# A change to a kernel

A Trainium2 kernel in raw Bass. Each change is traced through the code before it is run; then its result is given, and at the end why.

## The inputs

From the reference program:

~~~python
kernel_name = 'mk_decoder_preln_d4_seqx_r8_a053f0'
~~~

The reference program's inputs, by name, type and shape:

~~~text
x: float32 [8, 256, 128]
ctx_768: float32 [8, 256, 96]
L0_attn_Wq: float32 [128, 128]
L0_attn_Wk: float32 [128, 128]
L0_attn_Wv: float32 [128, 128]
L0_attn_rel_table: float32 [255, 16]
L0_attn_gamma: float32 [128]
L0_attn_beta: float32 [128]
L0_xattn_Wq: float32 [128, 1024]
L0_xattn_Wk: float32 [96, 1024]
L0_xattn_Wv: float32 [96, 1024]
L0_xattn_Wo: float32 [1024, 128]
L0_xattn_bo: float32 [128]
L0_ffn_gate_w: float32 [8, 128]
L0_ffn_gate_b: float32 [8]
L0_ffn_w1: float32 [8, 128, 512]
L0_ffn_b1: float32 [8, 512]
L0_ffn_w2: float32 [8, 512, 128]
L0_ffn_b2: float32 [8, 128]
L1_attn_w: float32 [128, 512]
L1_attn_u: float32 [128, 512]
L1_attn_bias: float32 [512]
L1_xattn_Wq: float32 [128, 512]
L1_xattn_Wk: float32 [96, 512]
L1_xattn_Wv: float32 [96, 512]
L1_xattn_Wout: float32 [512, 128]
L1_xattn_bout: float32 [128]
L1_ffn_gate_w: float32 [8, 128]
L1_ffn_w1: float32 [8, 128, 128]
L1_ffn_b1: float32 [8, 128]
L1_ffn_w2: float32 [8, 128, 128]
L1_ffn_b2: float32 [8, 128]
L1_ffn_w3: float32 [8, 128, 128]
L1_ffn_b3: float32 [8, 128]
L1_ffn_sw1: float32 [256, 128]
L1_ffn_sw2: float32 [256, 128]
L1_ffn_sw3: float32 [128, 256]
L2_attn_Wq: float32 [128, 128]
L2_attn_Wk: float32 [128, 128]
L2_attn_Wv: float32 [128, 128]
L2_attn_Wo: float32 [128, 128]
L2_attn_bo: float32 [128]
L2_xattn_Wq: float32 [128, 128]
L2_xattn_bq: float32 [128]
L2_xattn_Wk: float32 [96, 128]
L2_xattn_bk: float32 [128]
L2_xattn_Wv: float32 [96, 128]
L2_xattn_bv: float32 [128]
L2_xattn_Wo: float32 [128, 128]
L2_xattn_bo: float32 [128]
L2_ffn_router_w: float32 [16, 128]
L2_ffn_bias: float32 [16]
L2_ffn_gate_w: float32 [16, 128, 128]
L2_ffn_up_w: float32 [16, 128, 128]
L2_ffn_down_w: float32 [16, 128, 128]
L2_ffn_sh_gate_w: float32 [128, 256]
L2_ffn_sh_up_w: float32 [128, 256]
L2_ffn_sh_down_w: float32 [256, 128]
L3_attn_Wq: float32 [128, 128]
L3_attn_bq: float32 [128]
L3_attn_Wk: float32 [128, 128]
L3_attn_bk: float32 [128]
L3_attn_Wv: float32 [128, 128]
L3_attn_bv: float32 [128]
L3_attn_Wp: float32 [128, 128]
L3_attn_bp: float32 [128]
L3_xattn_w_q: float32 [128, 1024]
L3_xattn_w_k: float32 [96, 1024]
L3_xattn_w_v: float32 [96, 1024]
L3_xattn_w_o: float32 [1024, 128]
L3_xattn_b_o: float32 [128]
L3_ffn_gate_W: float32 [8, 128]
L3_ffn_W_gate: float32 [8, 512, 128]
L3_ffn_W_up: float32 [8, 512, 128]
L3_ffn_W_down: float32 [8, 128, 512]
~~~

## The kernel

This version passes the check below. Parts that the changes do not touch are left out, as marked.

~~~python
from contextlib import ExitStack
import numpy as np
import concourse.bass as bass
from concourse import mybir
F32 = mybir.dt.float32
BF16 = mybir.dt.bfloat16
F16 = mybir.dt.float16
ALU = mybir.AluOpType
ACT = mybir.ActivationFunctionType
AX = mybir.AxisListType
P = 128
B, S, D, CD = 8, 256, 128, 96
T = S // P
NT = B * T
TOK = B * S
LN_EPS = 1e-5
REL_ROWS = 255
MASKED = -1e30
SINK_ITERS, SINK_EPS = 20, 0.05
SINK_RUNS = [5, 5, 5, 4]
CLAMP = 10000.0
FLT_MIN = float(np.finfo(np.float32).tiny)
ATT = {
# ... lines 24 to 30 left out
FFN = {
# ... lines 32 to 35 left out
LAYERS = ["L0a", "L0x", "L0f", "L1a", "L1x", "L1f", "L2a", "L2x", "L2f", "L3a", "L3x", "L3f"]
HALO = 32
PADS = S + 2 * HALO
ROWS = {}
# ... lines 40 to 44 left out
ROWS_W = _at
WIDE = {}
# ... lines 47 to 50 left out
WIDE_W = _at
COLS = {}
# ... lines 53 to 56 left out
COLS_W = _at
WEIGHTS = {}
def _place(layer, region, parts):
    at = 0
    for name, cols, rows in parts:
        WEIGHTS[f"{layer}_{name}"] = (region, at, cols, rows)
        at += cols
# ... lines 64 to 67 left out
_place("L3a", "wL3a", [("wqkv", 384, 128), ("wp", 128, 128)])
_place("L1x", "wL1x", [("wq", 512, 128), ("wk", 512, CD), ("wv", 512, CD), ("wo", 512, 128)])
for _l in ("L0x", "L3x"):
    _place(_l, "wB", [("wq", 1024, 128), ("wk", 1024, CD), ("wv", 1024, CD), ("wo", 1024, 128)])
_place("L1f", "wB", [("w1", 1024, 128), ("w2", 1024, 128), ("w3", 1024, 128),
                     ("sg", 256, 128), ("su", 256, 128), ("sd", 256, 128)])
_place("L0f", "wA", [("up", 4096, 128), ("down", 4096, 128)])
_place("L2f", "wA", [("gate", 2304, 128), ("up", 2304, 128), ("down", 2304, 128)])
_place("L3f", "wA", [("gate", 4096, 128), ("up", 4096, 128), ("down", 4096, 128)])
GATES = {"L0f": (0, 8), "L1f": (8, 8), "L2f": (16, 16), "L3f": (32, 8)}
REGION_W = {"wL0a": 384, "wL1a": 1024, "wL2a": 512, "wL2x": 512, "wL3a": 512, "wL1x": 2048,
            "wB": 4096, "wA": 12288}
FREED_BY = {"L1f": "L0x", "L3x": "L1f", "L2f": "L0f", "L3f": "L2f"}
AHEAD = 4
RING = 8
LATE = ("wo", "tail")
BIAS_CHUNKS = 8
HALVES = 8
def side_schedule():
    sched = {}
    def put(layer, step, item):
        if item[0] == "tail" and layer == LAYERS[-1]:
            return
        sched.setdefault((layer, step), []).append(item)
    for b in range(B):
        put("init", b, ("tail", b))
    for layer in LAYERS:
        if layer in ATT:
            a = ATT[layer]
            U = a["H"]
            if layer == "L2x":
                put(layer, -3, ("nan",))
            for b in range(B):
                if a["dh"] == 64:
                    J = a["H"] // 2
                    for p in range(J):
                        put(layer, b * J + p - AHEAD, ("qk", b, p))
# ... lines 105 to 129 left out
        elif layer in FFN:
            put(layer, -2, ("gate",))
            E = len(FFN[layer]["chunks"])
# ... lines 133 to 161 left out
def build(nc, d, out):
    sched, order, bank_of, behind = side_schedule()
    last_block = LAYERS[-1]
    def before(layer):
        i = LAYERS.index(layer)
        return "init" if i == 0 else LAYERS[i - 1]
# ... lines 168 to 195 left out
    N_VAR = B * (1 + len([l for l in LAYERS if l != "L3f"]) + ("L0a" in LAYERS))
    PER_VAR = 2 if last_block == "L0a" else 1
# ... lines 198 to 208 left out
    with ExitStack() as ctx:
        def sb(name, shape, dt=F32):
            return ctx.enter_context(nc.sbuf_tensor(name, shape, dt))
        def sem(name):
            return ctx.enter_context(nc.semaphore(name))
        psS = [ctx.enter_context(nc.psum_tensor(f"psS{i}", [P, 512], F32)) for i in range(2)]
        psT = [ctx.enter_context(nc.psum_tensor(f"psT{i}", [P, 512], F32)) for i in range(2)]
        psO = [ctx.enter_context(nc.psum_tensor(f"psO{i}", [P, 512], F32)) for i in range(2)]
        psM = [ctx.enter_context(nc.psum_tensor(f"psM{i}", [P, 512], F32)) for i in range(2)]
        psH = [psS[0], psS[1], psT[0], psT[1]]
        x = sb("x", [P, NT, D])
        xTs = sb("xTs", [P, 2, TOK])
# ... lines 221 to 230 left out
        W = {r: sb(r, [P, w]) for r, w in REGION_W.items()}
        gw = sb("gw", [P, 40])
        bias_parts = sb("bias_parts", [P, ROWS_W], BF16)
        bias_raw = W["wA"][:, REGION_W["wA"] - 4096:REGION_W["wA"] - 4096 + ROWS_W]
        wide = sb("wide", [P, WIDE_W])
        cols = sb("cols", [P, COLS_W])
        ident = sb("ident", [P, P])
        ones = sb("ones", [P, P])
        onesb = sb("onesb", [P, P], BF16)
        identb = sb("identb", [P, P], BF16)
        band = sb("band", [P, 2, 192], BF16)
        relT = o_sb
        hmask = sb("hmask", [P, 16])
        inv_keys = sb("inv_keys", [P, P])
        nanmask = sb("nanmask", [P, 1], mybir.dt.int32)
        quadmask = sb("quadmask", [P, 4])
        low = sb("low", [P, 1])
        crest = sb("crest", [P, 2, 2, 2])
        floor_ = sb("floor", [P, 2, 2, 2])
        tri = sb("tri", [P, 16, 16])
        mhalf = sb("mhalf", [P, 2])
        rsum = sb("rsum", [P, 2, 32])
        rrec = sb("rrec", [P, 32])
        peak = sb("peak", [P, 2, 2])
        total = sb("total", [P, 4, 2])
        share = sb("share", [P, 4, 2])
        stats = sb("stats", [P, T, 6])
        mv = sb("mv", [P, T, 2])
        ve = sb("ve", [P, T])
        rstd = sb("rstd", [P, T])
        xn = sb("xn", [P, T, D])
        lg = sb("lg", [P, NT, 16])
        wexp = sb("wexp", [P, NT, 16])
        nanf = sb("nanf", [P, 8])
        rel_rows = hT[:, 0, :, :]
        v_all = hT[:, :, :, :].rearrange("p a c n -> p (a c n)").rearrange("p (b k n) -> p b k n", b=B, k=2)
        rel_out = oT[:, :].rearrange("p (t h b d) -> p t h b d", t=T, h=16, b=B)
# ... lines 268 to 282 left out
        def q_pair(g):
            return qz[:, 512 * (g % RING):512 * (g % RING) + 256]
        def k_pair(g):
            return qz[:, 512 * (g % RING) + 256:512 * (g % RING) + 512]
        def v_pair(g):
            return v_sb[:, 256 * (g % RING):256 * (g % RING) + 256]
        def out_pair(b, p):
            return (oT[:, :], k_sb)[b % 2][:, 256 * p:256 * p + 256]
        def v_wide(layer, b):
            n = 2048 if layer == "L2a" else 1024
            at = 640 + (0 if layer == "L2a" else n * (b % 2))
            return kv[:, at:at + n].rearrange("p (c h d) -> p c h d", h=16, d=32)
        def v_mean(b):
            return kv[:, 3712 + 128 * (b % 2):3840 + 128 * (b % 2)]
        def q_small(b):
            return sg[:, b % 2, :]
        def k_of(layer, b):
            return kv[:, PADS * (b % 2):PADS * (b % 2) + (PADS if layer == "L2a" else S)]
        def q_masked(b, r):
            return qz[:, 1024 * (b % 2) + 256 * r:1024 * (b % 2) + 256 * r + 256]
        def prob_of(n, h):
            return prob[:, h, :] if n % 2 == 0 else qz[:, 2048 + 512 * h:2560 + 512 * h]
        def turned(h):
            return probT[:, h, :] if h < 2 else kv[:, 2688 + 512 * (h - 2):3200 + 512 * (h - 2)]
        def out_turned(n):
            return o_sb[:, n % 2, 256:512]
        def half_banks(m):
            return ((psS[0], psS[1]), (psO[1], psM[1]))[m % 2]
        def rel_bias(r, kt):
            return qz[:, 2048 * (r % 2) + 1024 * kt:2048 * (r % 2) + 1024 * kt + 1024]
        def h_state(b):
            return qz[:, 1536 + 256 * (b % 2):1792 + 256 * (b % 2)]
# ... lines 315 to 337 left out
        s_half_exp = sem("s_half_exp")
        s_half_clip = sem("s_half_clip")
        s_half_tr0 = sem("s_half_tr0")
        s_half_tr1 = sem("s_half_tr1")
        s_half_t0 = sem("s_half_t0")
        s_half_t1 = sem("s_half_t1")
        s_quad_pv = sem("s_quad_pv")
# ... lines 345 to 395 left out
        def w(layer, name):
            region, at, n, r = WEIGHTS[f"{layer}_{name}"]
            return W[region][0:r, at:at + n]
        def xT(layer):
            return xTs[:, LAYERS.index(layer) % 2, :]
        def wide_of(name):
            at, n = WIDE[name]
            return wide[:, at:at + n]
        def all_done(eng, layer):
            eng.wait_ge(s_side_done, moved[(before(layer), ("tail", B - 1))])
        def n_loads(layer):
            return 16 * sum(1 for k in WEIGHTS if k.startswith(layer + "_"))
        block = ctx.enter_context(nc.Block())
        @block.sync
        def _(sp):
# ... lines 411 to 416 left out
            for l in LAYERS:
# ... lines 418 to 423 left out
                if l == "L0a":
# ... lines 425 to 433 left out
                    for part in (0, 64, 96):
                        sp.dma_start(bias_raw[part:part + 1, :], d["rows"]).then_inc(s_load["bias"], 16)
            for l in LAYERS:
                if l not in FREED_BY:
# ... lines 438 to 453 left out
        def _(pool):
            g = g_ = nc.gpsimd
            step = [0]
            def link(ins):
                step[0] += 1
                ins.then_inc(s_const, 1)
                pool.wait_ge(s_const, step[0])
# ... lines 461 to 485 left out
            link(g.tensor_tensor(quadmask[:, :], quadmask[:, :], first[:, :, 3], ALU.add))
            link(g.memset(low[:, :], -CLAMP))
            powers = [0]
            def inverse_root():
                n = powers[0]
                powers[0] += 1
                pool.wait_ge(s_var, n + 1)
                g.tensor_tensor(rstd[:, :], ve[:, :], mhalf[:, :], ALU.pow).then_inc(s_rstd, 1)
            def pad_x(layer, b):
                if b >= 2:
                    pool.wait_ge(s_side_done, moved[(layer, ("v", b - 2))])
                g.tensor_copy(xpad[:, b % 2, HALO:HALO + S], xT(layer)[:, S * b:S * b + S]).then_inc(s_xpad, 1)
            def mask_queries(layer, b):
                q0 = quad0[layer]
                pool.wait_ge(s_side_done, moved[(layer, ("q" if layer == "L2a" else "qk", b))])
                for r in range(4):
                    if b >= 2:
                        pool.wait_ge(s_half_qk, 2 * (q0 + 4 * (b - 2) + r) + 2)
                    g.tensor_scalar(q_masked(b, r), q_small(b), quadmask[:, r:r + 1], 1.0, ALU.mult, ALU.mult).then_inc(s_qz, 1)
            def widen_values(b):
                if b >= 2:
                    pool.wait_ge(s_quad_pv, quad0["L0a"] + 4 * (b - 1))
                pool.wait_ge(s_side_done, moved[("L0a", ("v", b))])
                raw = v_flat[:, b, :].rearrange("p (c h d) -> p c h d", h=16, d=8)
                g.tensor_copy(v_wide("L0a", b)[:, :, :, 0:8], raw).then_inc(s_vwide, 1)
            def ready_values(layer):
                last = kv[:, 640:2688].rearrange("p (x d) -> p x d", d=32)
                link(g.memset(kv[:, 640:2688], 0.0))
                g.memset(last[:, :, 8:9], 1.0).then_inc(s_vones, 1)
                if layer == "L2a":
                    pool.wait_ge(s_vones, vones_no[layer] - 1)
                    g.memset(last[0:64, 32:64, 8:9], 0.0).then_inc(s_vones, 1)
                pool.wait_ge(s_vones, vones_no[layer])
            def clip_half(layer, m):
                n, a, H = m // 2, m % 2, 2 * quad0[layer] + m
                for i in range(2):
                    pool.wait_ge(s_half_exp, 2 * H + i + 1)
                    for t in range(T):
                        z = prob_of(n, 2 * a + i)[:, 256 * t:256 * t + 256]
                        ins = g.tensor_scalar(z, z, 1.0, floor_[:, m % 2, i, t:t + 1], ALU.min, ALU.max)
                    ins.then_inc(s_half_clip, 1)
            def split_biases(k):
                c, i = k // 5, k % 5
                n = ROWS_W // BIAS_CHUNKS
                z = (0, 64, 64, 96, 96)[i]
                rest, part = bias_raw[z:P, n * c:n * c + n], bias_parts[z:P, n * c:n * c + n]
                if i % 2 == 0:
                    g_.tensor_copy(part, rest).then_inc(s_bias_split, 1)
                else:
                    g_.tensor_tensor(rest, rest, part, ALU.subtract).then_inc(s_bias_split, 1)
                pool.wait_ge(s_bias_split, k + 1)
            def share_out(layer):
                g0, J = pair0[layer], ATT[layer]["H"] // 2
                if layer == "L0x":
                    pool.wait_ge(s_load["bias"], 48)
                    for k in range(5):
                        split_biases(k)
                for s in range(-1, B * J + 9):
# ... lines 544 to 609 left out
        def _(act):
# ... lines 611 to 613 left out
            def move(layer, item):
# ... lines 615 to 650 left out
                elif kind == "v":
                    ago = 1 if layer == "L2a" else 2
                    act.wait_ge(s_vones, vones_no[layer])
                    if b >= ago:
                        act.wait_ge(s_quad_pv, quad0[layer] + 4 * (b - ago + 1))
                    raw = m[:, :].rearrange("p (c h d) -> p c h d", h=16, d=8)
                    if layer == "L2a":
# ... lines 658 to 667 left out
                elif kind == "relout":
                    t, half = item[1], item[2]
                    ins = copy(rel_out[:, t, 8 * half:8 * half + 8, :, :].rearrange("p h b d -> p (h b d)"), m[:, :])
                elif kind in ("ot", "qT"):
                    ins = copy(oT[:, 0:256], m[:, 0:256]) if kind == "ot" else copy(oT[:, 256:512], m[:, 0:256])
                elif kind in ("wo", "hout"):
                    r = res_no[(layer, b)]
                    if r:
                        act.wait_ge(s_xadd, r)
                    ins = copy(o_res[:, :, :], m[:, 0:256].rearrange("p (t d) -> p t d", t=T))
                elif kind == "gate":
                    E = GATES[layer][1]
                    ins = copy(lg[:, :, 0:E], m[:, 0:NT * E].rearrange("p (n e) -> p n e", n=NT))
                ins.then_inc(s_side_done, 1)
            def moves(layer, step, late=None):
                for item in sched.get((layer, step), ()):
                    if late is None or late == (item[0] in LATE):
                        move(layer, item)
            def attention_wide(layer):
                g0, NP = pair0[layer], B * ATT[layer]["H"] // 2
                for s in range(-AHEAD, NP + 9):
                    moves(layer, s - 1, late=True)
                    if 0 <= s + 1 < NP:
                        g = g0 + s + 1
                        for i in range(2):
# ... lines 693 to 695 left out
                            for t in range(T):
                                ins = a_.activation(prob[:, 2 * (g % 2) + i, 256 * t:256 * t + 256],
                                                    psS[i][:, 256 * t:256 * t + 256], ACT.Exp, bias=peak[:, i, t:t + 1],
                                                    accum_out=total[:, 2 * (g % 2) + i, t:t + 1])
                            ins.then_inc(s_pair_exp, 1)
                    moves(layer, s, late=False)
                    if 0 <= s < NP:
                        g = g0 + s
                        act.wait_ge(s_pair_tr0, g + 1)
                        if g:
                            act.wait_ge(s_pair_pv, g)
                        copy(probT[:, 0, :], psT[0][:, :]).then_inc(s_pair_t0, 1)
            def attention(layer):
                a = ATT[layer]
                if a["dh"] == 64:
                    attention_wide(layer)
                    return
                K, q0, NH = a["keys"], quad0[layer], HALVES * B
                def exponentials(m, i):
                    n, h, H = m // 2, 2 * (m % 2) + i, 2 * q0 + m
                    act.wait_ge(s_half_max, 2 * H + i + 1)
                    if H >= 4:
                        act.wait_ge((s_half_tr0, s_half_tr1)[i], H - 3)
                    if layer == "L2x" and i == 0:
                        a_.activation(floor_[:, m % 2, :, :], crest[:, m % 2, :, :], ACT.Exp, bias=low[:, 0:1])
                    for t in range(T):
                        ins = a_.activation(prob_of(n, h)[:, K * t:K * t + K], half_banks(m)[i][:, K * t:K * t + K], ACT.Exp,
                                            bias=crest[:, m % 2, i, t:t + 1])
                    ins.then_inc(s_half_exp, 1)
                for m in range(-5, NH + 12):
                    moves(layer, m - 1)
                    if 0 <= m + 1 < NH:
                        exponentials(m + 1, 0)
                    n = m // 2 - 1
                    if m % 2 == 0 and 0 <= n < NH // 2:
                        act.wait_ge(s_quad_pv, q0 + n + 1)
                        if q0 + n >= 2:
                            act.wait_ge(s_quad_back, q0 + n - 1)
                        copy(out_turned(n), psO[0][:, 0:256]).then_inc(s_quad_out, 1)
                    if 0 <= m < NH:
                        H = 2 * q0 + m
                        act.wait_ge(s_half_tr0, H + 1)
                        if q0 + m // 2:
                            act.wait_ge(s_quad_pv, q0 + m // 2)
                        copy(turned(2 * (m % 2)), psT[0][:, :]).then_inc(s_half_t0, 1)
                    if 0 <= m + 1 < NH:
                        exponentials(m + 1, 1)
            def experts(layer):
                f = FFN[layer]
                E = len(f["chunks"])
                NE = B * E
                hop = hop0[layer]
                ahead = f["ahead"]
                for n in range(-ahead, NE + 4):
                    if n + ahead < NE:
                        e = (n + ahead) % E
                        g = exp0[layer] + n + ahead
                        C = f["chunks"][e]
                        if f["glu"]:
                            for c in range(C):
                                act.wait_ge(s_hfull, hop + 1)
                                if hop >= 2:
                                    act.wait_ge(s_hop, hop - 1)
                                a_.activation(sg[:, hop % 2, :], psH[hop % 4][:, 0:256], ACT.Silu).then_inc(s_sg, 1)
                                hop += 1
                        else:
                            if n + ahead == 0:
                                act.wait_ge(s_load["vec"], 32)
                            if g >= 2:
                                act.wait_ge(s_down, g - 1)
                            for c in range(0, C, 2):
                                act.wait_ge(s_hfull, hop + 1)
                                for i in range(2):
                                    at = COLS[layer + "_b1"] + 4 * e + c + i
                                    ins = a_.activation(hT[:, g % 2, c + i, :], psH[hop % 4][:, 256 * i:256 * i + 256],
                                                        ACT.Gelu, bias=cols[:, at:at + 1])
                                ins.then_inc(s_hop, 1)
                                hop += 1
                    if n >= -1:
                        moves(layer, n)
            for b in range(B):
                moves("init", b)
            for layer in LAYERS:
                if layer in ATT:
                    attention(layer)
                elif layer in FFN:
                    moves(layer, -2)
                    if layer != "L3f":
                        if layer == "L2f":
                            act.wait_ge(s_side_done, moved[(layer, ("gate",))])
                        else:
                            act.wait_ge(s_routing_in, rout_no[layer])
                        a_.activation(wexp[:, :, 0:GATES[layer][1]], lg[:, :, 0:GATES[layer][1]],
                                      ACT.Exp if layer == "L0f" else ACT.Sigmoid).then_inc(s_routing_exp, 1)
                    if layer == "L3f":
                        a_.preload_act_table_set("natural_log_exp_and_others")
                        for k in range(4):
                            act.wait_ge(s_sk_in, k + 1)
                            if k % 2 == 0:
                                a_.activation(sk_e[:, :, :], sk_d[:, :, :], ACT.Exp).then_inc(s_sk_act, 1)
                            elif k == 1:
                                a_.activation(sk_l[:, 0:16], sk_s[:, 0:16], ACT.Ln).then_inc(s_sk_act, 1)
                            else:
                                a_.activation(sk_l[:, 0:8], psO[1][:, 0:8], ACT.Ln).then_inc(s_sk_act, 1)
                        for r in range(len(SINK_RUNS) + 1):
                            act.wait_ge(s_sk_in, 5 + 2 * r)
                            a_.activation(sk_e[:, :, :], la[:, :, :], ACT.Exp).then_inc(s_sk_act, 1)
                            if r < len(SINK_RUNS):
                                act.wait_ge(s_sk_in, 6 + 2 * r)
                                a_.activation(sk_l[:, 0:24], sk_uv, ACT.Ln).then_inc(s_sk_act, 1)
                    experts(layer)
                elif layer == "L1f":
                    moves(layer, -2)
                    act.wait_ge(s_routing_in, rout_no[layer])
                    a_.activation(wexp[:, :, 0:8], lg[:, :, 0:8], ACT.Exp).then_inc(s_routing_exp, 1)
                    act.wait_ge(s_load["vec"], 32)
                    for b in range(B):
                        for e in range(9):
                            step = 9 * b + e
                            if e < 8:
# ... lines 816 to 820 left out
                                a_.activation(hT[:, n % 2, 0, :], psT[n % 2][:, 0:256], ACT.Silu,
                                              bias=cols[:, at:at + 1]).then_inc(s_h1, 1)
                            else:
                                for c in range(2):
                                    act.wait_ge(s_shg, 2 * b + c + 1)
                                    if b:
                                        act.wait_ge(s_shh, 2 * (b - 1) + c + 1)
                                    a_.activation(sg[:, c, :], psS[c][:, 0:256], ACT.Silu).then_inc(s_shs, 1)
                            moves(layer, step)
                    moves(layer, 72)
                    moves(layer, 73)
                    moves(layer, 74)
                elif layer == "L1a":
                    act.wait_ge(s_load["vec"], 32)
                    for b in range(B + 1):
                        if b < B:
# ... lines 837 to 844 left out
                            act.wait_ge(s_c, b + 1)
                            a_.activation(tanh_c, c_state, ACT.Tanh).then_inc(s_tc, 1)
                        moves(layer, b)
                elif layer == "L3a":
                    for b in range(-1, B + 2):
                        if b + 1 < B:
                            for t in range(T):
                                n = T * (b + 1) + t
                                qk3, va3 = qk3s[:, (b + 1) % 2], va3s[:, (b + 1) % 2]
                                act.wait_ge(s_sub, n + 1)
                                a_.activation(qk3[:, t, :], qk3[:, t, :], ACT.Exp).then_inc(s_ex3, 1)
                                if b >= 1:
                                    act.wait_ge(s_ctx3, b)
                                copy(va3[:, t, 0:128], psS[t][:, 256:384]).then_inc(s_v3, 1)
                        moves(layer, b)
        @block.tensor
        def _(pe):
# ... lines 862 to 864 left out
            def across(out_, in_):
                return nc.tensor.transpose(out_, in_, ident[:, :])
            def row_bias(out_, name, at=0, n=128, stop=True):
                return mm(out_, onesb[:, :], bias_parts[:, ROWS[name] + at:ROWS[name] + at + n], start=False, stop=stop)
            def fill(layer, item):
# ... lines 870 to 946 left out
                elif kind == "wo":
                    wide_heads = layer in ATT and ATT[layer]["dh"] == 64
                    J = ATT[layer]["H"] // 2 if wide_heads else 1
# ... lines 950 to 974 left out
            def fills(layer, step, late=None):
                for item in sched.get((layer, step), ()):
                    if late is None or late == (item[0] in LATE):
                        fill(layer, item)
            def attention_wide(layer):
                g0, J = pair0[layer], ATT[layer]["H"] // 2
                NP = B * J
                def scores(n):
                    g = g0 + n
                    if g:
                        pe.wait_ge(s_pair_exp, 2 * g)
                    pe.wait_ge(s_side_done, moved[(layer, ("qk", n // J, n % J))])
                    for t in range(T):
                        for i in range(2):
                            rows = slice(64 * i, 64 * i + 64)
                            ins = mm(psS[i][:, 256 * t:256 * t + 256], q_pair(g)[rows, P * t:P * t + P], k_pair(g)[rows, :],
                                     start=True, stop=True)
                            if t == T - 1:
                                ins.then_inc(s_pair_qk, 1)
                def turn(n):
                    g = g0 + n
                    for i in range(2):
                        pe.wait_ge(s_pair_norm, 2 * g + i + 1)
                        if g:
                            pe.wait_ge((s_pair_t0, s_pair_t1)[i], g)
                        for kt in range(2):
                            for t in range(T):
                                ins = across(psT[i][:, 256 * kt + P * t:256 * kt + P * t + P],
                                             prob[:, 2 * (g % 2) + i, 256 * t + P * kt:256 * t + P * kt + P])
                        ins.then_inc((s_pair_tr0, s_pair_tr1)[i], 1)
                def weigh(n):
                    g = g0 + n
                    pe.wait_ge(s_vevict, evicted[(layer, ("v", n // J, n % J))])
                    pe.wait_ge(s_pair_t0, g + 1)
                    pe.wait_ge(s_pair_t1, g + 1)
                    if g >= 2:
                        pe.wait_ge(s_pair_out, g - 1)
                    for kt in range(2):
                        for i in range(2):
                            ins = mm(psO[g % 2][64 * i:64 * i + 64, 0:256], v_pair(g)[:, P * kt + 64 * i:P * kt + 64 * i + 64],
                                     probT[:, i, 256 * kt:256 * kt + 256], start=kt == 0, stop=kt == 1)
                    ins.then_inc(s_pair_pv, 1)
# ... lines 1017 to 1025 left out
            def attention(layer):
# ... lines 1027 to 1033 left out
                def scores(m):
                    b, r, H = m // HALVES, m // 2 % 4, 2 * q0 + m
                    banks = half_banks(m)
                    if H >= 2:
                        pe.wait_ge(s_half_exp, 2 * H - 2)
                    if m == 1 and early:
                        pe.wait_ge(s_side_done, moved[early[-1]])
                    pe.wait_ge(s_qz, 4 * (B * small_no[layer] + b) + r + 1)
                    if m % HALVES == 0:
                        pe.wait_ge(s_side_done, moved[(layer, ("k" if layer == "L2a" else "qk", b))])
                    if layer == "L2a":
                        for i in range(2):
                            mm(banks[i][:, 0:2 * K], identb[:, :], band[:, :, :].rearrange("p h k -> p (h k)"),
                               start=True, stop=False)
                    for t in range(T):
                        for i in range(2):
                            at = 32 * (2 * (m % 2) + i)
                            keys = k_of(layer, b)[at:at + 32, P * t:P * t + K] if layer == "L2a" else k_of(layer, b)[at:at + 32, :]
                            ins = mm(banks[i][:, K * t:K * t + K], q_masked(b, r)[at:at + 32, P * t:P * t + P], keys,
                                     start=layer != "L2a", stop=layer != "L2a" or t == T - 1)
                    ins.then_inc(s_half_qk, 1)
                def turn(m):
                    n, H = m // 2, 2 * q0 + m
                    for i in range(2):
                        if layer == "L2x":
                            pe.wait_ge(s_half_clip, 2 * m + i + 1)
                        else:
                            pe.wait_ge(s_half_exp, 2 * H + i + 1)
                        if H:
                            pe.wait_ge((s_half_t0, s_half_t1)[i], H)
                        for kt in range(2):
                            for t in range(T):
                                at = K * t + (K - P) * kt
                                ins = across(psT[i][:, 256 * kt + P * t:256 * kt + P * t + P],
                                             prob_of(n, 2 * (m % 2) + i)[:, at:at + P])
                        ins.then_inc((s_half_tr0, s_half_tr1)[i], 1)
                def weigh(n):
                    b, r, Q = n // 4, n % 4, q0 + n
                    if layer == "L0a":
                        pe.wait_ge(s_vwide, b + 1)
                    elif r == 0:
                        pe.wait_ge(s_side_done, moved[(layer, ("v", b))])
                    pe.wait_ge(s_half_t0, 2 * Q + 2)
                    pe.wait_ge(s_half_t1, 2 * Q + 2)
                    if Q:
                        pe.wait_ge(s_norm, Q)
                    vw = v_wide(layer, b)
                    for kt in range(2):
                        for t in range(T if layer == "L2a" else 1):
                            for h in range(4):
                                part = slice(P * t, P * t + P) if layer == "L2a" else slice(0, 256)
                                ins = mm(psO[0][32 * h:32 * h + 32, part], vw[:, 2 * kt + t if layer == "L2a" else kt, 4 * r + h, :],
                                         turned(h)[:, 256 * kt:256 * kt + 256][:, part], start=kt == 0 and t == 0,
                                         stop=kt == 1 and (t == T - 1 or layer != "L2a"))
                    ins.then_inc(s_quad_pv, 1)
                def back(n):
                    pe.wait_ge(s_quad_out, q0 + n + 1)
                    for t in range(T):
                        ins = across(psO[0][:, 256 + P * t:256 + P * t + P], out_turned(n)[:, P * t:P * t + P])
                    ins.then_inc(s_quad_back, 1)
                for m in range(-5, NH + 12):
                    if m % 2 == 0 and 0 <= m // 2 - 1 < NH // 2:
                        weigh(m // 2 - 1)
                    if 0 <= m < NH:
                        turn(m)
                    if m % 2 and 0 <= (m - 3) // 2 < NH // 2:
                        back((m - 3) // 2)
                    if 0 <= m + 2 < NH:
                        scores(m + 2)
                    fills(layer, m)
            def experts(layer):
                f = FFN[layer]
                E, glu = len(f["chunks"]), f["glu"]
                NE = B * E
                hop = [hop0[layer]]
                hops_of = {}
                def up(n):
                    b, e = n // E, n % E
                    toks = xT(layer)[:, S * b:S * b + S]
                    at = 128 * sum(f["chunks"][:e])
                    for c in range(0, f["chunks"][e], 1 if glu else 2):
                        if hop[0] >= 4:
                            pe.wait_ge(s_hop, hop[0] - 3)
                        bank = psH[hop[0] % 4]
                        for i in range(2):
                            if glu:
                                lhsT = w(layer, ("gate", "up")[i])[:, at + 128 * c:at + 128 * c + 128]
                            else:
                                lhsT = w(layer, "up")[:, at + 128 * (c + i):at + 128 * (c + i) + 128]
                            ins = mm(bank[:, 256 * i:256 * i + 256], lhsT, toks, start=True, stop=True)
                        ins.then_inc(s_hfull, 1)
                        hop[0] += 1
                    hops_of[n] = hop[0]
                def down(n):
                    e, g = n % E, exp0[layer] + n
                    C = f["chunks"][e]
                    at = 128 * sum(f["chunks"][:e])
                    pe.wait_ge(s_hop, hops_of[n])
                    if g >= 2:
                        pe.wait_ge(s_acc, g - 1)
                    for t in range(T):
                        o = psO[g % 2][:, P * t:P * t + P]
                        for c in range(C):
                            ins = mm(o, hT[:, g % 2, c, P * t:P * t + P], w(layer, "down")[:, at + 128 * c:at + 128 * c + 128],
                                     start=c == 0, stop=c == C - 1 and layer != "L0f")
                        if layer == "L0f":
                            ins = row_bias(o, "L0f_b2", 128 * e)
                    ins.then_inc(s_down, 1)
                for n in range(-f["ahead"], NE + 4):
                    if n + f["ahead"] < NE:
                        up(n + f["ahead"])
                    if n >= -1:
                        fills(layer, n)
                    if 0 <= n < NE:
                        down(n)
# ... lines 1149 to 1176 left out
                    def from_x(b):
                        if b:
                            pe.wait_ge(s_ga, b)
                        for i in range(4):
                            ins = mm(psH[i][:, 0:256], w(layer, "w")[:, P * i:P * i + P], xT(layer)[:, S * b:S * b + S],
                                     start=True, stop=b == 0)
                        if b == 0:
                            ins.then_inc(s_g, 1)
# ... lines 1185 to 1197 left out
                    def spread(n):
                        b, e = n // 8, n % 8
                        if n == 0:
                            pe.wait_ge(s_routing_in, rout_no[layer] + 1)
                        if n >= 2:
                            pe.wait_ge(s_xs, n - 1)
                        if b and e < 2:
                            pe.wait_ge(s_shh, 2 * b)
                        for t in range(T):
                            ins = mm(psS[n % 2][:, P * t:P * t + P],
                                     wexp[:, T * b + t, e:e + 1].broadcast_to([P, P]), ident[:, :], start=True, stop=True)
                        ins.then_inc(s_bc, 1)
                    def first(n):
                        e = n % 8
                        pe.wait_ge(s_xs, n + 1)
                        if n >= 2:
                            pe.wait_ge(s_h1, n - 1)
                        mm(psT[n % 2][:, 0:256], w(layer, "w1")[:, P * e:P * e + P], prob[:, n % 2, 0:256],
                           start=True, stop=True).then_inc(s_a1, 1)
# ... lines 1217 to 1267 left out
                    def project(b):
                        for t in range(T):
                            if b:
                                pe.wait_ge(s_v3, T * (b - 1) + t + 1)
                            mm(psS[t][:, 0:384], xT(layer)[:, S * b + P * t:S * b + P * t + P], w(layer, "wqkv"),
                               start=True, stop=False)
                            row_bias(psS[t][:, 0:384], "L3a_bqkv", 0, 384).then_inc(s_qkv, 1)
# ... lines 1275 to 1287 left out
        def _(dve):
# ... lines 1289 to 1291 left out
            def link(ins):
                steps[0] += 1
                ins.then_inc(s_dve, 1)
                dve.wait_ge(s_dve, steps[0])
            powers, normed = [0], [0]
            def moments(src, eps):
                link(spread(src))
                variance(eps)
            def spread(src):
                for t in range(T):
                    ins = v.bn_stats(stats[:, t, :], src[:, t, :])
                return ins
            def variance(eps):
                for t in range(T):
                    ins = v.bn_aggr(mv[:, t, :], stats[:, t, :])
                link(ins)
                if powers[0]:
                    dve.wait_ge(s_rstd, powers[0])
                ts(ve[:, :], mv[:, :, 1], eps, None, ALU.add).then_inc(s_var, 1)
                powers[0] += 1
            def center(dst, src):
                dve.wait_ge(s_rstd, powers[0])
                for t in range(T):
                    ins = ts(dst[:, t, :], src[:, t, :], mv[:, t, 0:1], rstd[:, t:t + 1], ALU.subtract, ALU.mult)
                return ins
            def tiles(b):
                return x[:, T * b:T * b + T, :]
            def tail_sum(layer, b):
                if layer != "L0a":
                    dve.wait_ge(s_side_done, moved[(layer, ("hout" if layer == "L1a" else "wo", b))])
                ins = tt(tiles(b), tiles(b), o_res[:, :, :], ALU.add)
                ins.then_inc(s_xadd, 1)
                dve.wait_ge(s_xadd, res_no[(layer, b)] + 1)
            def tail_piece(layer, b, i):
                if i == 0:
                    tail_sum(layer, b)
                elif i == 1:
                    link(spread(tiles(b)))
                elif i == 2:
                    variance(LN_EPS)
                elif i == 3:
                    tail_center(layer, b)
            def tail_moments(layer, b):
                moments(tiles(b), LN_EPS)
            def tail_center(layer, b):
                if normed[0]:
                    dve.wait_ge(s_side_full, tail_order[normed[0] - 1] + 1)
                normed[0] += 1
                center(xn, tiles(b)).then_inc(s_xn, 1)
            def largest_first(src, n, E, dst):
                gt = qz[:, 0:n * E * E].rearrange("p (n e j) -> p n e j", n=n, e=E)
                eq = kv[:, 0:n * E * E].rearrange("p (n e j) -> p n e j", n=n, e=E)
                vj = src.unsqueeze(2).broadcast_to([P, n, E, E])
                ve_ = src.unsqueeze(3).broadcast_to([P, n, E, E])
                tt(gt, vj, ve_, ALU.is_gt)
                link(tt(eq, vj, ve_, ALU.is_equal))
                link(tt(eq, eq, tri[:, 0:E, 0:E].unsqueeze(1).broadcast_to([P, n, E, E]), ALU.mult))
                link(tt(gt, gt, eq, ALU.add))
                link(v.tensor_reduce(dst, gt, AX.X, ALU.add))
# ... lines 1351 to 1375 left out
            def over_e(col, E):
                return col.unsqueeze(2).broadcast_to([P, NT, E])
            def routing(layer):
# ... lines 1379 to 1435 left out
                elif layer == "L3f":
# ... lines 1437 to 1446 left out
                    link(tt(la, sk_d, over_e(sk_l[:, 0:16], E), ALU.subtract))
                    v.tensor_reduce(sk_col[:, 0:8], by_col(la), AX.X, ALU.max).then_inc(s_sk_v, 1)
                    dve.wait_ge(s_sk_pe, 1)
                    link(v.tensor_reduce(sk_m[:, 16:17], psO[0][:, 0:128], AX.X, ALU.max))
# ... lines 1451 to 1515 left out
            def attention_wide(layer):
                g0, J = pair0[layer], ATT[layer]["H"] // 2
                NP = B * J
                for s in range(-AHEAD, NP + 9):
# ... lines 1520 to 1548 left out
                    if 0 <= s < NP:
                        g = g0 + s
                        dve.wait_ge(s_pair_tr1, g + 1)
                        if g:
                            dve.wait_ge(s_pair_pv, g)
                        v.tensor_copy(probT[:, 1, :], psT[1][:, :]).then_inc(s_pair_t1, 1)
            def attention(layer):
                a = ATT[layer]
# ... lines 1557 to 1564 left out
                def maxima(m):
                    H = 2 * q0 + m
                    dve.wait_ge(s_half_qk, H + 1)
                    for i in range(2):
                        ins = v.tensor_reduce(crest[:, m % 2, i, :], half_banks(m)[i][:, 0:2 * K].rearrange("p (t k) -> p t k", t=T),
                                              AX.X, ALU.max, negate=True)
                        if layer != "L2x":
                            ins.then_inc(s_half_max, 1)
                    if layer == "L2x":
                        link(ins)
                        if H >= 2:
                            dve.wait_ge(s_half_exp, 2 * H - 2)
                        ts(crest[:, m % 2, :, :], crest[:, m % 2, :, :], CLAMP, -CLAMP, ALU.min, ALU.max).then_inc(s_half_max, 2)
                def second_turned(m):
                    H = 2 * q0 + m
                    dve.wait_ge(s_half_tr1, H + 1)
                    if q0 + m // 2:
                        dve.wait_ge(s_quad_pv, q0 + m // 2)
                    v.tensor_copy(turned(2 * (m % 2) + 1), psT[1][:, :]).then_inc(s_half_t1, 1)
                def normalize(n):
                    b, r, Q = n // 4, n % 4, q0 + n
                    o = psO[0][:, 256:512].rearrange("p (t h c) -> p t h c", t=T, h=4)
                    rec = rrec[:, 0:8].rearrange("p (t h) -> p t h", t=T)
                    dve.wait_ge(s_quad_back, Q + 1)
                    if r == 0 and b >= 2 and layer != "L0a":
                        dve.wait_ge(s_side_full, order[(layer, ("ot", b - 2, 0))] + 1)
                    link(v.reciprocal(rec, o[:, :, :, 8]))
                    dst = o_sb[:, b % 2, 0:256].rearrange("p (t h d) -> p t h d", t=T, d=8)[:, :, 4 * r:4 * r + 4, :]
                    ins = tt(dst, o[:, :, :, 0:8], rec.unsqueeze(3).broadcast_to([P, T, 4, 8]), ALU.mult)
                    if layer == "L2x" and r == 3:
                        link(ins)
                        dve.wait_ge(s_side_done, moved[(layer, ("vmean", b))])
                        for t in range(T):
                            ins = v.copy_predicated(o_sb[:, b % 2, P * t:P * t + P], nanmask[:, :].broadcast_to([P, P]), v_mean(b))
                    ins.then_inc(s_norm, 1)
                def add_relative(b):
                    dve.wait_ge(s_norm, q0 + 4 * (b + 1))
                    if b == 0:
                        dve.wait_ge(s_side_done, moved[(layer, ("relout", 1, 1))])
                        dve.wait_ge(s_load["vec"], 32)
                    for t in range(T):
                        o = o_sb[:, b % 2, P * t:P * t + P].rearrange("p (h d) -> p h d", d=8)
                        ins = tt(o, o, rel_out[:, t, :, b, :], ALU.add)
                    link(ins)
                    moments(o_sb[:, b % 2, 0:256].rearrange("p (t d) -> p t d", t=T), 1e-3)
                def inner_norm(b):
                    link(center(o_res, o_sb[:, b % 2, 0:256].rearrange("p (t d) -> p t d", t=T)))
                    link(tt(o_res[:, :, :], o_res[:, :, :], wide_of("gamma").unsqueeze(1).broadcast_to([P, T, D]), ALU.mult))
                    link(tt(o_res[:, :, :], o_res[:, :, :], wide_of("beta").unsqueeze(1).broadcast_to([P, T, D]), ALU.add))
                for m in range(-2, NH + 12):
                    if 0 <= m < NH:
                        second_turned(m)
                    if m % 2 and 0 <= (m - 3) // 2 < NH // 2:
                        normalize((m - 3) // 2)
                    if m + 2 < NH:
                        maxima(m + 2)
                    b, step = m // HALVES - 1, m % HALVES
                    if 0 <= b < B:
                        if layer == "L0a" and step == 2:
                            add_relative(b)
                        if layer == "L0a" and step == 3:
                            inner_norm(b)
                        if step == 4:
                            tail_piece(layer, b, 0)
                        if step == 5:
                            tail_piece(layer, b, 1)
                            tail_piece(layer, b, 2)
                        if step == 6 and layer != last_block:
                            tail_piece(layer, b, 3)
            def experts(layer):
                f = FFN[layer]
                E, glu = len(f["chunks"]), f["glu"]
                NE = B * E
                hop = hop0[layer]
                ahead = f["ahead"]
                def gated(n):
                    nonlocal hop
                    g = exp0[layer] + n
                    if g >= 2:
                        dve.wait_ge(s_down, g - 1)
                    for c in range(f["chunks"][n % E]):
                        dve.wait_ge(s_sg, hop + 1 - glu_hop0)
                        tt(hT[:, g % 2, c, :], sg[:, hop % 2, :], psH[hop % 4][:, 256:512], ALU.mult).then_inc(s_hop, 1)
                        hop += 1
                for n in range(-ahead, NE + 4):
                    if n + ahead < NE and glu and ahead == 1:
                        gated(n + ahead)
                    m = n - 1
                    if 0 <= m < NE:
                        b, e, g = m // E, m % E, exp0[layer] + m
                        dve.wait_ge(s_down, g + 1)
                        if g:
                            dve.wait_ge(s_acc, g)
                        for t in range(T):
                            o, xt = psO[g % 2][:, P * t:P * t + P], x[:, T * b + t, :]
                            if layer == "L2f" and e == E - 1:
                                ins = tt(xt, o, xt, ALU.add)
                            else:
                                ins = stt(xt, o, wexp[:, T * b + t, e:e + 1], xt, ALU.mult, ALU.add)
                        ins.then_inc(s_acc, 1)
                    if n + ahead < NE and glu and ahead == 2:
                        gated(n + ahead)
                    if layer == "L2f" and 0 <= m < NE and e in (2, 5, 8, 11) and b + 1 < B:
                        pick_four(b + 1, e // 3)
                    if 0 <= m < NE and m % E == E - 1 and layer != "L3f":
                        dve.wait_ge(s_acc, g + 1)
                        tail_moments(layer, b)
                    m = n - 2
                    if 0 <= m < NE and m % E == E - 1 and layer != last_block:
                        tail_center(layer, m // E)
# ... lines 1675 to 1705 left out
                    def scale_x(n):
                        b = n // 8
                        dve.wait_ge(s_bc, n + 1)
                        if n >= 2:
                            dve.wait_ge(s_a1, n - 1)
                        tt(prob[:, n % 2, 0:256], xT(layer)[:, S * b:S * b + S], psS[n % 2][:, 0:256],
                           ALU.mult).then_inc(s_xs, 1)
# ... lines 1713 to 1791 left out
def kernel(**a):
# ... lines 1793 to 1796 left out
    def chunked(m):
        return m.reshape(-1, P, m.shape[-1]).transpose(1, 0, 2).reshape(P, -1)
    def by_expert(m):
        return m.transpose(1, 0, 2).reshape(m.shape[1], -1)
# ... lines 1801 to 1807 left out
    turn = np.arange(P).reshape(4, 4, 8).transpose(1, 0, 2).reshape(P)
# ... lines 1809 to 1840 left out
    for name, z in f.items():
        z = np.ascontiguousarray(z)
        arrays["in_" + name] = z
        d[name] = nc.dram_tensor("in_" + name, z.shape, mybir.dt.from_np(z.dtype), kind="ExternalInput").ap()
    d["rel_ext"] = nc.dram_tensor("rel_ext", (528, 16), F32, kind="Internal").ap()
    out = nc.dram_tensor("out", (TOK, D), F32, kind="ExternalOutput").ap()
# ... lines 1847 to 1850 left out
~~~

## The check

Each version is built for the chip and then run in the instruction-level simulator with its race detector on. The run must end, and the outputs must be finite and agree with the reference within bounds. A version can fail by a data race, a semaphore race, a deadlock, NaN or inf, wrong values, a read of memory that it has not written, or a refusal by the build. The simulator fills memory that was never written with NaN and refuses most reads of bytes that still belong to an earlier tile. The race detector takes semaphore waits and drains, with what follows from them, as order. Queue order serves between TensorE's matmuls and transposes, except in the row-tile case below; on another engine it does not order a compute instruction's write after an earlier compute instruction's read, whatever the distance. It also counts as data races, when nothing orders them, two engines on one PSUM bank and 32-partition quadrant, reads included; two matmuls from different row tiles of one tiling mode into one bank and quadrant; and two Pool instructions in which different Q7 cores both read or both write the same 16 partitions, the cores being counted from each operand's start partition. A wait on an engine's compute instruction covers its earlier compute instructions. Most reads of SBUF or PSUM bytes last written under another tensor's name are refused, padding included.

## Change 1, to the kernel above

~~~diff
--- before.py
+++ after.py
@@ -83,6 +83,7 @@
 LATE = ("wo", "tail")
 BIAS_CHUNKS = 8
 HALVES = 8
+LAG = 1
 def side_schedule():
     sched = {}
     def put(layer, step, item):
@@ -246,7 +247,7 @@
         quadmask = sb("quadmask", [P, 4])
         low = sb("low", [P, 1])
         crest = sb("crest", [P, 2, 2, 2])
-        floor_ = sb("floor", [P, 2, 2, 2])
+        floor_ = sb("floor", [P, 4, 2, 2])
         tri = sb("tri", [P, 16, 16])
         mhalf = sb("mhalf", [P, 2])
         rsum = sb("rsum", [P, 2, 32])
@@ -522,7 +523,7 @@
                     pool.wait_ge(s_half_exp, 2 * H + i + 1)
                     for t in range(T):
                         z = prob_of(n, 2 * a + i)[:, 256 * t:256 * t + 256]
-                        ins = g.tensor_scalar(z, z, 1.0, floor_[:, m % 2, i, t:t + 1], ALU.min, ALU.max)
+                        ins = g.tensor_scalar(z, z, 1.0, floor_[:, m % 4, i, t:t + 1], ALU.min, ALU.max)
                     ins.then_inc(s_half_clip, 1)
             def split_biases(k):
                 c, i = k // 5, k % 5
@@ -717,7 +718,7 @@
                     if H >= 4:
                         act.wait_ge((s_half_tr0, s_half_tr1)[i], H - 3)
                     if layer == "L2x" and i == 0:
-                        a_.activation(floor_[:, m % 2, :, :], crest[:, m % 2, :, :], ACT.Exp, bias=low[:, 0:1])
+                        a_.activation(floor_[:, m % 4, :, :], crest[:, m % 2, :, :], ACT.Exp, bias=low[:, 0:1])
                     for t in range(T):
                         ins = a_.activation(prob_of(n, h)[:, K * t:K * t + K], half_banks(m)[i][:, K * t:K * t + K], ACT.Exp,
                                             bias=crest[:, m % 2, i, t:t + 1])
@@ -726,18 +727,19 @@
                     moves(layer, m - 1)
                     if 0 <= m + 1 < NH:
                         exponentials(m + 1, 0)
-                    n = m // 2 - 1
-                    if m % 2 == 0 and 0 <= n < NH // 2:
+                    z = m - LAG
+                    n = z // 2 - 1
+                    if z % 2 == 0 and 0 <= n < NH // 2:
                         act.wait_ge(s_quad_pv, q0 + n + 1)
                         if q0 + n >= 2:
                             act.wait_ge(s_quad_back, q0 + n - 1)
                         copy(out_turned(n), psO[0][:, 0:256]).then_inc(s_quad_out, 1)
-                    if 0 <= m < NH:
-                        H = 2 * q0 + m
+                    if 0 <= z < NH:
+                        H = 2 * q0 + z
                         act.wait_ge(s_half_tr0, H + 1)
-                        if q0 + m // 2:
-                            act.wait_ge(s_quad_pv, q0 + m // 2)
-                        copy(turned(2 * (m % 2)), psT[0][:, :]).then_inc(s_half_t0, 1)
+                        if q0 + z // 2:
+                            act.wait_ge(s_quad_pv, q0 + z // 2)
+                        copy(turned(2 * (z % 2)), psT[0][:, :]).then_inc(s_half_t0, 1)
                     if 0 <= m + 1 < NH:
                         exponentials(m + 1, 1)
             def experts(layer):
@@ -1092,12 +1094,13 @@
                         ins = across(psO[0][:, 256 + P * t:256 + P * t + P], out_turned(n)[:, P * t:P * t + P])
                     ins.then_inc(s_quad_back, 1)
                 for m in range(-5, NH + 12):
-                    if m % 2 == 0 and 0 <= m // 2 - 1 < NH // 2:
-                        weigh(m // 2 - 1)
-                    if 0 <= m < NH:
-                        turn(m)
-                    if m % 2 and 0 <= (m - 3) // 2 < NH // 2:
-                        back((m - 3) // 2)
+                    z = m - LAG
+                    if z % 2 == 0 and 0 <= z // 2 - 1 < NH // 2:
+                        weigh(z // 2 - 1)
+                    if 0 <= z < NH:
+                        turn(z)
+                    if z % 2 and 0 <= (z - 3) // 2 < NH // 2:
+                        back((z - 3) // 2)
                     if 0 <= m + 2 < NH:
                         scores(m + 2)
                     fills(layer, m)
@@ -1612,10 +1615,11 @@
                     link(tt(o_res[:, :, :], o_res[:, :, :], wide_of("gamma").unsqueeze(1).broadcast_to([P, T, D]), ALU.mult))
                     link(tt(o_res[:, :, :], o_res[:, :, :], wide_of("beta").unsqueeze(1).broadcast_to([P, T, D]), ALU.add))
                 for m in range(-2, NH + 12):
-                    if 0 <= m < NH:
-                        second_turned(m)
-                    if m % 2 and 0 <= (m - 3) // 2 < NH // 2:
-                        normalize((m - 3) // 2)
+                    z = m - LAG
+                    if 0 <= z < NH:
+                        second_turned(z)
+                    if z % 2 and 0 <= (z - 3) // 2 < NH // 2:
+                        normalize((z - 3) // 2)
                     if m + 2 < NH:
                         maxima(m + 2)
                     b, step = m // HALVES - 1, m % HALVES
~~~

### Trace

1. Hunks in order.
- `LAG = 1` is a new constant.
- `floor_` goes from `[P, 2, 2, 2]` to `[P, 4, 2, 2]`: 32 to 64 bytes per partition.
- `clip_half` (Pool) reads `floor_[:, m % 4, i, t:t + 1]`.
- `exponentials` (ScalarE) writes `floor_[:, m % 4, :, :]`.
- The ScalarE loop moves the `out_turned` copy (psO[0] to o_sb) and the `turned` copy (psT[0] to probT or kv) to `z = m - LAG`.
- The TensorE loop moves `weigh`, `turn` and `back` to z. `scores(m + 2)` and `fills(layer, m)` stay.
- The VectorE loop moves `second_turned` and `normalize` to z. `maxima`, `add_relative`, `inner_norm` and `tail_piece` stay.
All three narrow layers that come through `attention` (L0a, L2a, L2x) are affected.

2. Bounds and trip counts. NH = 8·8 = 64, and m runs to 75, so z runs to 74. The last `turn(63)` is at m=64, the last `weigh(31)` at z=64 (m=65), the last `back(31)` and `normalize(31)` at z=65 (m=66). All fit. For negative z, `z % 2` is non-negative and `0 <= z // 2 - 1` guards. VectorE starts at m=-2, z=-3: nothing lagged runs. Index `m % 4` stays below 4. The growth of 32 bytes is small.

3. First trips. TensorE: m=-2 issues `scores(0)`, m=-1 `scores(1)`, m=0 `scores(2)` (now with no `turn(0)` before it), m=1 `turn(0)` then `scores(3)`. `scores(2)` waits `s_half_exp >= 2H - 2`, which means half 0 exponentiated, done by ScalarE at m=-1. `turn(0)` waits exp or clip of half 0. ScalarE at m=1 runs `exponentials(2, 0)`, the psT[0] copy for z=0, then `exponentials(2, 1)`. `maxima(2)` is at VectorE m=0, before `second_turned(0)` at m=1. No cycle appears.

4. Middle trip, z=10, m=11. TensorE: `weigh(4)` needs `s_half_t0 >= 2Q + 2`, that is, halves 8 and 9 copied (ScalarE m=9, 10), and `s_norm >= Q`, `normalize(3)` at VectorE z=9. `turn(10)` needs copy 9. ScalarE then copies psO[0] for n=4 and half 10 after `s_quad_pv`, which `weigh(4)` supplies first. `back(4)` comes at z=11. The lagged group keeps its internal order on every engine, so the waits among its members close as before.

5. Does the prob ring survive? `exponentials(m, i)` waits `(s_half_tr0, s_half_tr1)[i], H - 3`, covering `turn(m-4)` for that i. ScalarE issues half m at iteration m-1; `turn(m-4)` is at TensorE iteration m-3. Two iterations of slack remain, and the wait itself protects the bytes.

6. Is crest still safe? `maxima(m)` writes `crest[m % 2]` after `s_half_qk >= H + 1`. `scores(m)` waited for exponentials through m-2, and ScalarE's floor activation precedes those on its FIFO queue, covered by the wait on the later instruction. This chain contains no lagged member.

7. floor_ is the delicate buffer. ScalarE writes slot m%4 for both i, with old readers being `clip_half` of m-4 on Pool. The wait on `s_half_tr0` alone proves only clip i=0 of half m-4. What proves i=1? `s_half_max` for m follows `scores(m)`, issued at TensorE iteration m-2 after `turn(m-3)`, whose `pe.wait_ge(s_half_clip, 2 * m + i + 1)` covers clips through both parts of m-3. So m-4 is ordered. With two slots the reader would be m-2, which the lag no longer covers; four slots answer that. The new slots are written by the activation before each clip, and the clip waits `s_half_exp`, later on the same queue.

8. PSUM. `half_banks` uses psS, psO[1] and psM[1]; the lagged work uses psT and psO[0]. The page on PSUM in the Trainium skill says two engines on one bank and quadrant collide, reads included. psO[0]: `weigh` waits `s_norm`, the copy waits `s_quad_pv`, `back` waits `s_quad_out`, `normalize` waits `s_quad_back`: a closed chain. psT[i]: `turn` waits t0 or t1 of the previous half. No new pairing opens.

9. turned and out_turned. Both copies wait `s_quad_pv >= q0 + z // 2`, so `weigh` of the previous quad has read probT and kv[2688:3712]. `out_turned(n)` waits `s_quad_back` for n-2. Indices all use z consistently.

10. VectorE's unshifted pieces. `add_relative(b)` at m=8b+10 waits `s_norm >= q0 + 4(b+1)`. `normalize(4b+3)` now sits at z=8b+9, m=8b+10, earlier in the same iteration. It arrives just in time. Outside L0a, the tail at m=8b+12 waits for moved "wo"; TensorE can still reach fill step 8b+13, since `turn(8b+12)` needs of VectorE's copies none later than `second_turned(8b+11)`, which stands before the tail.

11. Side work against the lag. The "v" move for L2a waits `quad0 + 4 * (b - ago + 1)` with ago=1, so `weigh(4b-1)`, now TensorE m=8b+1, which needs ScalarE's copy of half 8b-1 at m=8b. As `moves(layer, m - 1)` starts the iteration, a "v" item at step 8b-1 would block; 8b to 8b+2 works. The passing version admitted 8b-1 to 8b+1. Likewise an "ot" fill at step 8b+9 would precede `back(4b+3)` at m=8b+10. The steps sit in the omitted part of `side_schedule`, so this cannot be settled here.

12. Layer ends. The next layer's TensorE work follows the whole loop in order; the final `weigh` has waited for all psT copies. The Pool's `widen_values(b)` waits for weighs two batches back and keeps ample room.

13. Weighing. No printed line gives a race or wrong value. The riskiest new access, the floor write into slot m%4, is closed by `pe.wait_ge(s_half_clip, 2 * m + i + 1)` through `scores` and `s_half_max`. The residual risk is a deadlock from a side item placed one step too early in unseen lines. The forecast is a pass.

Verdict before the run: it passes the check (chance of passing: 73 in 100).

### Result

The version passed the check. It also gave the right result on a Trainium2 chip.

## Why change 1 passed

A near version failed with a data race:

~~~text
RaceCondition: Single-core race (core 0)
WRITE(floor) without proper synchronization with prior op READ(floor) which is Pool instruction #685, but this WRITE is only synchronized with Pool instructions through #682.
Prior Instruction I-1436 :  PL TensorScalarPtr wait:S[s_half_exp]>=257 out=[dt.float32@prob_set:[[2048, 128], [1, 256]]] in=[dt.float32@prob_set:[[2048, 128], [1, 256]], 1, dt.float32@floor_set:[[8, 128], [1, 1]]] op0=AluOpType.min reverse0=False op1=AluOpType.max reverse1=False apply_transpose=False is_tensor_scalar_addr=False is_scalar_tensor_tensor=False is_tensor_tensor_scan=False negate_second_output=False 
[cut]
~~~

From that version to this one:

~~~diff
--- before.py
+++ after.py
@@ -248,5 +248,5 @@
         low = sb("low", [P, 1])
         crest = sb("crest", [P, 2, 2, 2])
-        floor_ = sb("floor", [P, 2, 2, 2])
+        floor_ = sb("floor", [P, 4, 2, 2])
         tri = sb("tri", [P, 16, 16])
         mhalf = sb("mhalf", [P, 2])
@@ -524,5 +524,5 @@
                     for t in range(T):
                         z = prob_of(n, 2 * a + i)[:, 256 * t:256 * t + 256]
-                        ins = g.tensor_scalar(z, z, 1.0, floor_[:, m % 2, i, t:t + 1], ALU.min, ALU.max)
+                        ins = g.tensor_scalar(z, z, 1.0, floor_[:, m % 4, i, t:t + 1], ALU.min, ALU.max)
                     ins.then_inc(s_half_clip, 1)
             def split_biases(k):
@@ -719,5 +719,5 @@
                         act.wait_ge((s_half_tr0, s_half_tr1)[i], H - 3)
                     if layer == "L2x" and i == 0:
-                        a_.activation(floor_[:, m % 2, :, :], crest[:, m % 2, :, :], ACT.Exp, bias=low[:, 0:1])
+                        a_.activation(floor_[:, m % 4, :, :], crest[:, m % 2, :, :], ACT.Exp, bias=low[:, 0:1])
                     for t in range(T):
                         ins = a_.activation(prob_of(n, h)[:, K * t:K * t + K], half_banks(m)[i][:, K * t:K * t + K], ACT.Exp,
~~~

The riskiest spot is the reuse of `floor_`. ScalarE writes it in `exponentials(m, 0)`; Pool reads it in `clip_half`. The write waits `s_half_max`. That comes from `maxima(m)`, which waits for `scores(m)`, issued on TensorE at iteration m-2.

Without the lag, `turn(m-2)` stood before `scores(m)`, so its `pe.wait_ge(s_half_clip, 2 * m + i + 1)` covered the clips that read the old slot of two. With `LAG = 1`, `turn(m-3)` is the last one there. A two-slot ring would therefore rewrite a slot whose reader, clip m-2, nothing orders. The `m % 4` ring makes the old reader m-4, which that line covers for both i.

The near version keeps `m % 2`, and the message shows the effect. I-1436 waits `s_half_exp >= 257`; with `2 * H + i + 1`, that is H = 128, i = 0. It likely is half m = 0 of L2x, reading slot 0 (the operand's step of 8 fits the smaller buffer). The write is synchronized with Pool only through #682, short of #685. The message is cut before the writer; it likely is the activation for m = 2, for which the lag covers clips only through m = -1.

The check's rule decides: a write after another engine's read needs semaphore order.

The trace in hindsight. The forecast was right. Step 7 decided it: it followed `s_half_max` back through `scores(m)` to `turn(m-3)` and said that two slots would leave reader m-2 uncovered, which is the fault the near version shows. Step 11 left open whether the "v" and "ot" items sit too early, in the omitted part of `side_schedule`; the pass settles that no such deadlock occurs in this version. Their exact steps remain unprinted. The correct result on the chip is a separate run; no chip run of the near version is shown.

To carry over. When a stage that waits for a buffer's readers is delayed by an iteration, retrace which reader the writer's wait chain still covers and check that the ring is deep enough for that reader to be the slot's old one.
